# A change to a kernel

A Trainium2 kernel in raw Bass. Each change is traced through the code before it is run; then its result is given, and at the end why.

## The inputs

From the reference program:

~~~python
kernel_name = 'mk_gnn_preln_d2_gnn_r8_3f8e70'
~~~

The reference program's inputs, by name, type and shape:

~~~text
x: float32 [12500, 64]
src: int32 [212500]
dst: int32 [212500]
edge_attr_64: float32 [212500, 64]
L0_gnn_Wl: float32 [3, 64, 64]
L0_gnn_Wr: float32 [3, 64, 64]
L0_gnn_b: float32 [3, 64]
L1_gnn_W0: float32 [128, 64]
L1_gnn_b0: float32 [64]
L1_gnn_W1: float32 [64, 64]
L1_gnn_b1: float32 [64]
L1_gnn_W2: float32 [64, 64]
L1_gnn_b2: float32 [64]
~~~

## The kernel

This version passes the check below. Parts that the changes do not touch are left out, as marked.

~~~python
from contextlib import ExitStack
import concourse.bass as bass
from concourse import mybir
F32 = mybir.dt.float32
F16 = mybir.dt.float16
BF16 = mybir.dt.bfloat16
F8 = mybir.dt.float8e4
F8E5 = mybir.dt.float8e5
I32 = mybir.dt.int32
U8 = mybir.dt.uint8
U16 = mybir.dt.uint16
ALU = mybir.AluOpType
ACT = mybir.ActivationFunctionType
AX = mybir.AxisListType
N = 12500
E = 212500
D = 64
LAYERS = 3
EPS = 1e-5
GP = 125
GT = N // GP
GE = E // GP
P = 128
LO = 125
HI = N // LO
G = 5
NB = 26
DB = 375
BLOCK = DB + LO
SUBS = BLOCK // LO
SKEW = 3
DENSE = NB * DB
TILES_D = DENSE // LO
TILES_S = HI - TILES_D
NG = N // G
NT = NG // LO
DG = DB // G
HI2 = HI // 2
HALF = HI2 * G
COLS = HALF + G
NO_COL = 510
WORDS = HI2 * DB
TRI = 3
QUAD = 4
UNITS = DG // TRI
PER_GROUP = 5
BATCHES = UNITS // PER_GROUP
W = TRI * PER_GROUP
C_WORDS = 63
L_WORDS = 32
ONE_E5 = 0x3C
BYTE_STEP = 0x20
PS_SLOTS = 2
ROW = 425
ROWS = E // ROW
ROW_SLOTS = 13
HEADS = 4
EQ_SLOTS = 3
HT_SLOTS = 6
PARTS = ((0, 8), (8, 12), (12, 16))
COUNT_MAX = 15.5
A_SCALE = 512.0
LOW_SCALE = 2048.0
MAX_H = 60000.0
CHUNKS = 5
CHUNK = HI // CHUNKS
CHUNK_WORDS = WORDS // CHUNKS
SR = 17
NS = E // (LO * SR)
SPAN = 152
S_WORDS = SPAN // 4
SE_WORDS = N + SPAN
GC = TILES_S + 1
FIRST_S = NS - GC
SP_FIRST = DENSE - 2 * LO
# ... lines 76 to 85 stand in the diff
        def sb(name, shape, dt=F32, stack=ctx):
            return stack.enter_context(nc.sbuf_tensor(name, shape, dt))
        def pb(name, shape, dt=F32, stack=ctx):
            return stack.enter_context(nc.psum_tensor(name, shape, dt))
        def sem(name, stack=ctx):
            used.append(stack.enter_context(nc.semaphore(name)))
            return used[-1]
        def pool_dma_sem(name):
            return kept.enter_context(nc.semaphore(name))
        matrix = nc.dram_tensor("matrix", (NB, P, WORDS), U16).ap()
        h_T = [nc.dram_tensor(f"h_T{i}", (D, NB * BLOCK), F32).ap() for i in range(LAYERS)]
        rcnt_d = nc.dram_tensor("rcnt_d", (1, NB * BLOCK), F32).ap()
        rcnt_n = nc.dram_tensor("rcnt_n", (1, N), F32).ap()
        h_tab = [nc.dram_tensor(f"h_tab{i}", (N, 2 * D), F16).ap() for i in range(LAYERS)]
        H_all = [sb(f"H{i}", [P, HI, 2 * D], F16) for i in range(2)]
        H = [h[0:LO, :, :] for h in H_all]
        low = sb("low", [P, NG], F16)
        col = sb("col", [P, NG], F16)
        rel_word = sb("rel_word", [LO, NS * SR], U16)
        rel_value = sb("rel_value", [LO, NS * SR], BF16)
        base_i = sb("base_i", [1, NS], I32)
        base_sp = sb("base_sp", [1, GC], I32)
        gidx = sb("gidx", [P, GC * SR], I32)
        ident = sb("ident", [P, P])
        wl = sb("wl", [P, LAYERS, D])
        wr = sb("wr", [D + 1, LAYERS, D])
        w0a = sb("w0a", [P, D])
        w0v = sb("w0v", [D, D])
        w1 = sb("w1", [D, D])
        w2 = sb("w2", [D, D])
        b01 = sb("b01", [D, 2])
        b2_bc = sb("b2_bc", [LO, D])
        flags = sb("flags", [P, 4])
        ps_build = [pb(f"ps_build{i}", [P, 2, 512]) for i in range(PS_SLOTS)]
        ps_S = [pb(f"ps_S{i}", [P, 512]) for i in range(2)]
        ps_mix = pb("ps_mix", [P, 512])
        ps_turn = pb("ps_turn", [P, 512])
        constants = sem("constants")
        sp_turns, act_turns, pe_turns, pool_turns = sem("sp_turns"), sem("act_turns"), sem("pe_turns"), sem("pool_turns")
        def by_tile(a):
            return a.rearrange("(h p) d -> p h d", p=LO)
        with ExitStack() as part:
            def psb(name, shape, dt=F32):
                return sb("p_" + name, shape, dt, part)
            X = psb("X", [LO, HI, D])
            Y = psb("Y", [LO, HI, D])
            stat = psb("stat", [LO, 3, HI])
            heads_i = psb("heads_i", [LO, HEADS], I32)
            heads_f = psb("heads_f", [LO, HEADS])
            lim_all = psb("lim", [P, NG], U16)
            lim = lim_all[0:LO, :]
            ones = psb("ones", [1, P])
            ones_h = psb("ones_h", [P, 1], BF16)
            limit_i = psb("limit_i", [LO, NT], I32)
            limit = psb("limit", [LO, NT])
            turn_i = psb("turn_i", [1, 2, NB], I32)
            turn = psb("turn", [1, 2, NB])
            row_f = psb("row_f", [LO, NT])
            row_i = psb("row_i", [LO, NT], I32)
            begin_f = psb("begin_f", [LO, NT])
            begin_i = psb("begin_i", [LO, NT], I32)
            rows_all = psb("rows", [P, ROW_SLOTS, ROW], I32)
            rows = rows_all[0:LO, :, :]
            below = psb("below", [LO, 512])
            work = psb("work", [P, 3, NT, P])
# ... lines 151 to 337 left out
            def _(dve):
# ... lines 339 to 368 left out
                nc.vector.tensor_tensor(Y[:, :, :], X[:, :, :], m.unsqueeze(2).broadcast_to((LO, HI, D)),
# ... lines 370 to 377 left out
                nc.vector.tensor_tensor(Y[:, :, :], Y[:, :, :], v.unsqueeze(2).broadcast_to((LO, HI, D)), ALU.mult).then_inc(normed, 1)
# ... lines 379 to 433 left out
                    nc.vector.scalar_tensor_tensor(hi_f[:, at, :], hi_f[:, at, :], float(G), ok[:, at, :], ALU.mult, ALU.add).then_inc(c_ok, 1)
                source(0, *PARTS[0])
                dve.wait_ge(off_copied, len(fours(0, NT)))
                for f in range(G):
                    if f == EQ_SLOTS:
                        source(1, *PARTS[1])
                    if f >= EQ_SLOTS:
                        dve.wait_ge(counted_ok, f - EQ_SLOTS + 1)
                    nc.vector.tensor_scalar(equal[:, f % EQ_SLOTS, :], off_T, float(f), None, ALU.is_equal).then_inc(equal_ok, 1)
                dve.wait_ge(counted_ok, G)
                step(nc.vector.tensor_reduce(flags[0:LO, 0:1], ps_cnt, AX.X, ALU.add))
                step(nc.vector.tensor_scalar(cnt[:, :, :].rearrange("p t f -> p f t"), ps_cnt.rearrange("p (f t) -> p f t", f=G), 1.0, None, ALU.max))
                nc.vector.reciprocal(cnt[:, :, :], cnt[:, :, :]).then_inc(cnt_ok, 1)
                for k in range(2, len(PARTS)):
                    source(k, *PARTS[k])
        A0 = sb("A0", [P, WORDS + DB + 1], U16)
        A1S = sb("A1S", [P, SE_WORDS])
        A1 = A1S[:, :].bitcast(U16)
        def counts(a, q):
            row = a[0:LO, (q // 2) * DB:(q // 2 + 1) * DB].bitcast(F8)
            return row.rearrange("p (w b) -> p w b", b=2)[:, :, q % 2]
        def tile_of(q):
            return q // 2 + HI2 * (q % 2)
        rcb = sb("rcb", [P, BLOCK])
        hT_in = sb("hT_in", [D + 1, BLOCK])
        h_rows = sb("h_rows", [LO, SUBS, D])
        scaled = sb("scaled", [P, BLOCK])
        hT_out = hT_in[0:D, :]
        halves = sb("halves", [LO, SUBS, 2 * D], F16)
        big = sb("big", [LO, SUBS, D])
        top = sb("top", [LO, 2])
        S_sp = sb("S_sp", [P, SP_COLS])
        ramp_s = sb("ramp_s", [LO, SR, S_WORDS], U16)
        here_s = sb("here_s", [LO, SR, S_WORDS], U16)
        onehot_s = sb("onehot_s", [P, 3, SR, S_WORDS], I32)
        chunk_in = [[sem(f"chunk_in{l}_{c}") for c in range(CHUNKS)] for l in range(1, LAYERS)]
        def load_chunk(sp, l, t, c):
            at = slice(c * CHUNK_WORDS, (c + 1) * CHUNK_WORDS)
            sp.dma_start(A0[:, at], matrix[bass.ds(t, 1), :, at].rearrange("o p c -> (o p) c")).then_inc(chunk_in[l - 1][c], 16)
        def hold(eng, turns, sem_, value, *more):
            eng.wait_ge(sem_, value)
            for s_, v_ in more:
                eng.wait_ge(s_, v_)
            eng.sem_inc(turns, 1)
        def fixed(i):
            return isinstance(i, int)
        def has_sparse(j):
            return SKEW <= j < NB - 1 if fixed(j) else True
        def subs(j):
            return SUBS if has_sparse(j) else SUBS - 1
        def dense_rows(a, j):
            return a[bass.ds(j * DB, DB), :].rearrange("(k p) d -> p k d", p=LO)
        def sparse_rows(a, j):
            return a[bass.ds((j - SKEW) * LO + DENSE, LO), :]
        class Node:
            def __init__(self, layer, stack):
                def s(name):
                    return sem(f"{name}{layer}", stack)
                self.summed, self.scaled = s("summed"), s("scaled")
                self.in_, self.hT_in, self.mixed = s("node_in"), s("hT_in"), s("mixed")
                self.gath = [pool_dma_sem(f"gath{layer}_{i}") for i in range(2)]
                self.ghot, self.ghere, self.gsummed, self.gadded, self.gzero = (
                    s("ghot"), s("ghere"), s("gsummed"), s("gadded"), s("gzero"))
                if layer < LAYERS - 1:
                    self.acted, self.turned, self.high, self.resid, self.low, self.placed = (
# ... lines 499 to 510 stand in the diff
            pool.wait_ge(nd.gath[0], 16 * SR * ((GC + 1) // 2))
            pool.wait_ge(nd.gath[1], 16 * SR * (GC // 2))
        def gather_dve_hot(dve, nd, u, *free):
            at = bass.ds((u + (FIRST_S - 1)) * SR, SR)
            for s_, v_ in free:
                dve.wait_ge(s_, v_)
            if not (fixed(u) and u == 1):
                dve.wait_ge(nd.ghot, u - 1)
            nc.vector.tensor_tensor(here_s[:, :, :], ramp_s[:, :, :], rel_word[:, at].unsqueeze(2).broadcast_to((LO, SR, S_WORDS)),
                                    ALU.is_equal).then_inc(nd.ghere, 1)
            if not (fixed(u) and u == 1):
                dve.wait_ge(nd.gsummed, u - 1)
            dve.wait_ge(nd.ghere, u)
            nc.vector.tensor_tensor(onehot_s[0:LO, 2, :, :], here_s[:, :, :],
                                    rel_value[:, at].unsqueeze(2).broadcast_to((LO, SR, S_WORDS)), ALU.mult).then_inc(nd.ghot, 1)
        def gather_pe_sum(pe, nd, u, m, par, G2, to):
            slot = 1 - par
            more = [(nd.gath[slot], (m + par) * (16 * SR))]
            if not (fixed(u) and u == 1):
                more.append((nd.gadded, u - 1))
            hold(pe, pe_turns, nd.ghot, u, *more)
            for r in range(SR):
                last = nc.tensor.matmul(to, G2[slot][0:LO, 2 * D * r:2 * D * (r + 1)], onehot_s[0:LO, 2, r, :].bitcast(F8E5),
                                        start=r == 0, stop=r == SR - 1)
            last.then_inc(nd.gsummed, 1)
        def gather_dve_add(dve, nd, u, of):
            base = dve.value_load(base_sp[0:1, bass.ds(u - 1, 1)], min_val=0, max_val=SP_COLS - SPAN)
            at = S_sp[:, bass.ds(base, SPAN)]
            dve.wait_ge(nd.gsummed, u)
            if fixed(u) and u == 1:
                dve.wait_ge(nd.gzero, 1)
            nc.vector.tensor_tensor(at, at, of, ALU.add).then_inc(nd.gadded, 1)
            dve.wait_ge(nd.gadded, u)
        def node_pe_mix(pe, nd, l, j):
            hold(pe, pe_turns, nd.scaled, j + 1, (nd.hT_in, 16 * j + 16))
            for k in range(subs(j)):
                to, at = ps_mix[0:LO, D * k:D * (k + 1)], slice(LO * k, LO * (k + 1))
                nc.tensor.matmul(to, scaled[:, at], wl[:, l, :], start=True, stop=False)
                last = nc.tensor.matmul(to, hT_in[:, at], wr[:, l, :], start=False, stop=True)
            last.then_inc(nd.mixed, 1)
        def node_pe_turn(pe, nd, j):
            hold(pe, pe_turns, nd.acted, j + 1)
            for k in range(subs(j)):
                last = nc.tensor.transpose(ps_turn[0:D, LO * k:LO * (k + 1)], h_rows[:, k, :], ident[0:LO, 0:LO])
            last.then_inc(nd.turned, 1)
        def node_dve_scale(dve, nd, j, bank):
            dve.wait_ge(nd.in_, 16 * j + 16)
            dve.wait_ge(nd.summed, j + 1)
            dense = nc.vector.tensor_tensor(scaled[:, 0:DB], ps_S[bank][:, 0:DB], rcb[:, 0:DB], ALU.mult)
            if has_sparse(j):
                nc.vector.scalar_tensor_tensor(scaled[:, DB:BLOCK], S_sp[:, bass.ds((j - SKEW) * LO + (DENSE - SP_FIRST), LO)], 1.0 / A_SCALE,
                                               rcb[:, DB:BLOCK], ALU.mult, ALU.mult).then_inc(nd.scaled, 1)
            else:
                dense.then_inc(nd.scaled, 1)
        def node_act_relu(act, nd, j):
            n = subs(j)
            mixed = ps_mix[0:LO, 0:n * D].rearrange("p (k d) -> p k d", d=D)
            act.wait_ge(nd.mixed, j + 1)
            if not (fixed(j) and j == 0):
                act.wait_ge(nd.placed, j)
                act.wait_ge(nd.rows_d, j * 16)
            if not (fixed(j) and j <= SKEW):
                act.wait_ge(nd.rows_s, (j - SKEW) * 16)
            nc.scalar.activation(halves[:, 0:n, 0:D], mixed, ACT.Relu).then_inc(nd.high, 1)
            nc.scalar.activation(h_rows[:, 0:n, :], mixed, ACT.Relu).then_inc(nd.acted, 1)
# ... lines 576 to 622 left out
        with ExitStack() as part:
# ... lines 624 to 631 left out
            G2 = [of_tail(SR * 2 * D) for i in range(2)]
# ... lines 633 to 637 left out
            half_of = spare[:, 10 * DG:11 * DG].bitcast(F32)
            word_of = sb("word_of", [P, 2, DG], U16, part)
            rowmax = sb("rowmax", [P, NB], F32, part)
            def bs(name):
                return sem("b_" + name, part)
            ramp_ok, onehots, built, rows_ok = bs("ramp_ok"), bs("onehots"), bs("built"), bs("rows_ok")
            act_evacuated, dve_evacuated = bs("act_evacuated"), bs("dve_evacuated")
            code_step, here_step = bs("code_step"), bs("here_step")
            a_stored = [bs("a_stored0"), bs("a_stored1")]
            nd = Node(0, part)
            A = [A0[:, :], A1]
            windows = [p_[:, :, :].rearrange("p b (w c) -> p (b w) c", c=256)[:, 0:TRI, 0:COLS] for p_ in ps_build]
            countrow = [a[:, WORDS:WORDS + DB] for a in A]
            gsum = ps_mix[:, SUBS * D:SUBS * D + SPAN]
            block = part.enter_context(nc.Block())
            def turns(eng, body):
                for i in range(6):
                    body(i // 2, i % 2)
                with eng.Fori(3, NB // 2 - 1) as m:
                    body(m, 0)
                    body(m, 1)
                for i in range(NB - 2, NB + 2):
                    body(i // 2, i % 2)
            def does(i, lag):
                return 0 <= i - lag < NB if fixed(i) else True
            def has_chunk(i):
                return 1 <= i <= GC if fixed(i) else True
            def by_dve(k):
                return k % PER_GROUP == PER_GROUP - 1
            def evacuated_by(i, k):
                if by_dve(k):
                    return dve_evacuated, i * BATCHES + k // PER_GROUP + 1
                return act_evacuated, i * (UNITS - BATCHES) + k - k // PER_GROUP + 1
            def words_of(par, k):
                return A[par][:, 0:WORDS + DB].rearrange("p (h g f) -> p g h f", h=HI2 + 1, f=G)[:, TRI * k:TRI * (k + 1), :, :]
            def counted(par, k):
                return windows[(par + k) % PS_SLOTS].rearrange("p g (h f) -> p g h f", f=G)
            @block.sync
            def _(sp):
                def body(m, par):
                    i = m * 2 + par
                    if does(i, 1):
                        hold(sp, sp_turns, act_evacuated, i * (UNITS - BATCHES))
                        hold(sp, sp_turns, dve_evacuated, i * BATCHES)
                        for c in range(CHUNKS):
                            at = slice(c * CHUNK_WORDS, (c + 1) * CHUNK_WORDS)
                            sp.dma_start(matrix[bass.ds(i - 1, 1), :, at].rearrange("o p c -> (o p) c"),
                                         A[1 - par][:, at]).then_inc(a_stored[1 - par], 16)
                        node_sp_load(sp, nd, 0, i - 1)
                    if does(i, 2):
                        node_sp_rows(sp, nd, 0, i - 2)
                        node_sp_store(sp, nd, 0, i - 2)
                    if does(i, 1):
                        node_sp_load_turned(sp, nd, 0, i - 1)
                    if fixed(i) and i == NB:
                        sp.wait_ge(a_stored[0], 16 * CHUNKS * (NB // 2))
                        sp.wait_ge(nd.summed, NB - 1)
                        for c in range(CHUNKS):
                            load_chunk(sp, 1, 0, c)
                turns(sp, body)
                sp.wait_ge(a_stored[1], 16 * CHUNKS * (NB // 2))
                node_sp_all_stored(sp, nd)
            @block.gpsimd
            def _(pool):
                nc.gpsimd.iota(ramp[:, :, :], pattern=[[0, W], [1, C_WORDS]], base=0, channel_multiplier=0).then_inc(ramp_ok, 1)
# ... lines 703 to 709 stand in the diff
            def _(pe):
                pe.wait_ge(ramp_ok, 5)
                def body(m, par):
                    i = m * 2 + par
                    for k in range(UNITS):
                        if does(i, 0):
                            batch = k // PER_GROUP
                            slot = (par + batch) % 2
                            if k % PER_GROUP == 0:
                                hold(pe, pe_turns, onehots, i * BATCHES + batch + 1)
                            if k >= PS_SLOTS:
                                hold(pe, pe_turns, *evacuated_by(i, k - PS_SLOTS))
                            elif not (fixed(i) and i == 0):
                                hold(pe, pe_turns, *evacuated_by(i - 1, k + UNITS - PS_SLOTS))
                            for g in range(TRI):
                                w = k % PER_GROUP * TRI + g
                                last = nc.tensor.matmul(windows[(par + k) % PS_SLOTS][:, g, :], onehot_l[:, slot, w, :].bitcast(F8E5),
                                                        onehot_c[:, slot, w, :].bitcast(F8E5)[:, 0:COLS], start=True, stop=True)
                            last.then_inc(built, 1)
                        if does(i, 1):
                            if k == 0:
                                more = [(nd.scaled, i - 2)] if not (fixed(i) and i < 3) else []
                                hold(pe, pe_turns, act_evacuated, i * (UNITS - BATCHES), (dve_evacuated, i * BATCHES), *more)
                            for q in range(QUAD * k, QUAD * k + QUAD):
                                last = nc.tensor.matmul(ps_S[1 - par][:, 0:DB], H[0][:, tile_of(q), :], counts(A[1 - par], q),
                                                        start=q == 0, stop=q == HI - 1)
                                if q == HI - 1:
                                    last.then_inc(nd.summed, 1)
                        if does(i, 2) and k == 4:
                            node_pe_mix(pe, nd, 0, i - 2)
                        if does(i, 2) and k == 9:
                            node_pe_turn(pe, nd, i - 2)
                        if has_chunk(i) and k == 20:
                            gather_pe_sum(pe, nd, i, m, par, G2, gsum)
                turns(pe, body)
            @block.scalar
            def _(act):
                def body(m, par):
                    i = m * 2 + par
                    for k in range(UNITS):
                        if does(i, 0) and not by_dve(k):
                            more = []
                            if k == 0 and not (fixed(i) and i < 2):
                                more = [(nd.summed, i - 1)]
                                more.append((rows_ok, i - 1))
                                more.append((a_stored[par], (i - par) * (8 * CHUNKS)))
                            hold(act, act_turns, built, i * UNITS + k + 1, *more)
                            nc.scalar.activation(words_of(par, k), counted(par, k), ACT.Copy).then_inc(act_evacuated, 1)
                        if does(i, 2) and k == 5:
                            node_act_relu(act, nd, i - 2)
                        if does(i, 2) and k == 11:
                            node_act_low(act, nd, i - 2)
                            node_act_turn(act, nd, i - 2)
                turns(act, body)
            @block.vector
            def _(dve):
                nc.vector.memset(hT_in[D:D + 1, :], 1.0).then_inc(ramp_ok, 1)
                dve.wait_ge(ramp_ok, 5)
                def code(i):
                    at = bass.ds(i * DG, DG)
                    def step(ins, k):
                        ins.then_inc(code_step, 1)
                        dve.wait_ge(code_step, i * 8 + k)
                    if not (fixed(i) and i == 0):
                        dve.wait_ge(onehots, i * BATCHES)
# ... lines 775 to 782 left out
                def batch_of(i, b, slot):
                    n = i * BATCHES + b
                    at = slice(b * W, (b + 1) * W)
                    if not (fixed(i) and i == 0 and b < 2):
                        dve.wait_ge(built, (n - 1) * PER_GROUP)
# ... lines 788 to 801 left out
                def body(m, par):
                    i = m * 2 + par
                    for b in range(BATCHES):
# ... lines 805 to 811 left out
                        if does(i, 1) and b == 0:
                            dve.wait_ge(act_evacuated, i * (UNITS - BATCHES))
# ... lines 814 to 823 left out
                        if does(i, 0):
                            k = b * PER_GROUP + PER_GROUP - 1
                            dve.wait_ge(built, i * UNITS + k + 1)
# ... lines 827 to 837 left out
        G2 = [low[:, 0:SR * 2 * D], col[:, 0:SR * 2 * D]]
# ... lines 839 to 842 left out
        ps_sum = [ps_build[1][:, k, 0:SPAN] for k in range(2)]
        gsum = ps_build[0][:, 1, 0:SPAN]
        class Chunk:
            def __init__(self, half, slot, shift):
                self.half, self.slot, self.shift, self.e = half, slot, shift, half * 2 + slot
                self.s = (self.e + FIRST_E) % NS if fixed(half) else self.e + shift
                self.early = fixed(half) and half == 0
            def act_fetch(self, act):
                rows_ = attr.rearrange("(s p r) d -> s p r d", p=LO, r=SR)[bass.ds(self.s, 1), :, :, :].rearrange("o p r d -> (o p) r d")
                act.dma_start(edges[0:DMA_P, self.slot, :, :], rows_[0:DMA_P, :, :]).then_inc(edges_in[self.slot], 16)
                act.dma_start(edges[DMA_P:LO, self.slot, :, :], rows_[DMA_P:LO, :, :]).then_inc(edges_in[self.slot], 16)
            def act_high(self, act):
                act.wait_ge(edges_in[self.slot], (self.half + 1) * 32)
                if not self.early:
                    act.wait_ge(esummed, self.e - 1)
                nc.scalar.activation(edge_halves[:, self.slot, :, 0:D], edges[:, self.slot, :, :], ACT.Copy).then_inc(ehigh, 1)
            def act_low(self, act):
                act.wait_ge(eresid, self.e + 1)
                nc.scalar.activation(edge_halves[:, self.slot, :, D:2 * D], edges[:, self.slot, :, :], ACT.Copy,
                                     scale=LOW_SCALE).then_inc(esplit, 1)
                act.wait_ge(esplit, self.e + 1)
                if not (fixed(self.e) and self.e + 2 >= NS):
                    Chunk(self.half + 1, self.slot, self.shift).act_fetch(act)
            def dve_hot(self, dve, *free):
                at = bass.ds(self.s * SR, SR)
                dve.wait_ge(edges_in[self.slot], (self.half + 1) * 32)
                nc.vector.tensor_reduce(emax[:, bass.ds(self.s, 1)], edges[:, self.slot, :, :], AX.XY, ALU.max,
                                        apply_absolute_value=True).then_inc(emaxed, 1)
                if not (fixed(self.e) and self.e == 0):
                    dve.wait_ge(hot, self.e)
                for s_, v_ in free:
                    dve.wait_ge(s_, v_)
                nc.vector.tensor_tensor(here_s[:, :, :], ramp_s[:, :, :], rel_word[:, at].unsqueeze(2).broadcast_to((LO, SR, S_WORDS)),
                                        ALU.is_equal).then_inc(ehere, 1)
                dve.wait_ge(emaxed, self.e + 1)
                dve.wait_ge(ehigh, self.e + 1)
                nc.vector.tensor_tensor(edges[:, self.slot, :, :], edges[:, self.slot, :, :], edge_halves[:, self.slot, :, 0:D],
                                        ALU.subtract).then_inc(eresid, 1)
                if not self.early:
                    dve.wait_ge(esummed, self.e - 1)
                dve.wait_ge(ehere, self.e + 1)
                nc.vector.tensor_tensor(onehot_s[0:LO, self.slot, :, :], here_s[:, :, :],
                                        rel_value[:, at].unsqueeze(2).broadcast_to((LO, SR, S_WORDS)), ALU.mult).then_inc(hot, 1)
            def pe_sum(self, pe):
                waits = [(esplit, self.e + 1)]
                if not self.early:
                    waits.append((eadded, self.e - 1))
                hold(pe, pe_turns, hot, self.e + 1, *waits)
                for r in range(SR):
                    last = nc.tensor.matmul(ps_sum[self.slot], edge_halves[:, self.slot, r, :], onehot_s[0:LO, self.slot, r, :].bitcast(F8E5),
                                            start=r == 0, stop=r == SR - 1)
                last.then_inc(esummed, 1)
            def dve_add(self, dve):
                base = dve.value_load(base_i[0:1, bass.ds(self.s, 1)], min_val=0, max_val=N - 1)
                at = SE[:, bass.ds(base, SPAN)]
                dve.wait_ge(esummed, self.e + 1)
                if self.early and self.slot == 0:
                    dve.wait_ge(zeroed, 1)
                nc.vector.tensor_tensor(at, at, ps_sum[self.slot], ALU.add).then_inc(eadded, 1)
                dve.wait_ge(eadded, self.e + 1)
        def layer(l):
            last_layer = l == LAYERS - 1
            with ExitStack() as part:
                def ls(name):
                    return sem(f"l{l}_{name}", part)
                def lsb(name, shape, dt=F32):
# ... lines 909 to 914 stand in the diff
                    rest = H_all[1][:, :, :].rearrange("p h d -> p (h d)").bitcast(F32)
                    spare = rest[0:LO, :]
                    x1, xc, sq, x1b, result, x_in = [spare[:, SUBS * D * k:SUBS * D * (k + 1)].rearrange("p (k d) -> p k d", d=D) for k in range(6)]
                    h2T, y0, y1 = [spare[0:D, 2 * BLOCK + BLOCK * k:3 * BLOCK + BLOCK * k] for k in range(2, 5)]
                    agg = rest[:, 7 * BLOCK:8 * BLOCK]
                    x_ok, xs_ok, aggd, x1_ok, centred, squared, varied, rooted, normed, turned2, h2_ok = (
                        ls("x_ok"), ls("xs_ok"), ls("aggd"), ls("x1_ok"), ls("centred"), ls("squared"), ls("varied"), ls("rooted"),
                        ls("normed"), ls("turned2"), ls("h2_ok"))
                    p0, y0_ok, p1, y1_ok, p2, x1b_ok, out_ok, out_d, out_s, step = (
                        ls("p0"), ls("y0_ok"), ls("p1"), ls("y1_ok"), ls("p2"), ls("x1b_ok"), ls("out_ok"),
                        ls("out_d"), ls("out_s"), ls("step"))
                block = part.enter_context(nc.Block())
                turn0 = (l - 1) * NB
                def turns(eng, body):
                    for i in range(6):
                        body(i // 2, i % 2)
                    if last_layer:
                        with eng.Fori(3, LATE_TURNS // 2 - 1) as m:
                            body(m, 0, FIRST_E - NS)
                            body(m, 1, FIRST_E - NS)
                        after = LATE_TURNS - 2
                    else:
                        with eng.Fori(3, (NS - FIRST_E) // 4 - 1) as m:
                            body(m, 0, FIRST_E)
                            body(m, 1, FIRST_E)
                        body((NS - FIRST_E) // 4 - 1, 0)
                        body((NS - FIRST_E) // 4 - 1, 1)
                        with eng.Fori((NS - FIRST_E) // 4, NB // 2 - 1) as m:
                            body(m, 0, FIRST_E - NS)
                            body(m, 1, FIRST_E - NS)
                        after = NB - 2
                    for i in range(after, NB + 1):
                        body(i // 2, i % 2)
                def multiplies(u):
                    return u < NB if fixed(u) else True
                def has_node(u):
                    return u >= 1 if fixed(u) else True
                def has_gather(u):
                    return 1 <= u <= GC if fixed(u) else True
                def edges_of(m, par, shift_):
                    u = m * 2 + par
                    if fixed(u) and not 0 <= u < (LATE_TURNS if last_layer else NB):
                        return []
                    return [Chunk(u + turn0, k, shift_) for k in range(2)]
                def edges_ahead(m, par, shift_):
                    now = edges_of(m, par, shift_)
                    then = edges_of(m, 1, shift_) if par == 0 else edges_of(m + 1, 0, shift_)
                    return (now[1:], then[:1])
                @block.sync
                def _(sp):
                    if last_layer:
                        sp.wait_ge(zeroed, 1)
                    def body(m, par, shift_=0):
                        u = m * 2 + par
                        def chunk(c):
                            if fixed(u) and u >= NB - 1:
                                if not last_layer and u == NB - 1:
                                    sp.wait_ge(consumed[c], NB)
                                    load_chunk(sp, l + 1, 0, c)
                                return
                            hold(sp, sp_turns, consumed[c], u + 1)
                            load_chunk(sp, l, u + 1, c)
                        chunk(0)
                        if has_node(u) and last_layer:
                            hold(sp, sp_turns, x1_ok, u)
                        if multiplies(u):
                            node_sp_load(sp, nd, l, u)
                            if last_layer:
                                sp.dma_start(x_in[:, 0:SUBS - 1, :], dense_rows(x, u)).then_inc(x_ok, 16)
                                if has_sparse(u):
                                    sp.dma_start(x_in[:, SUBS - 1, :], sparse_rows(x, u)).then_inc(xs_ok, 16)
                            if last_layer or not has_node(u):
                                node_sp_load_turned(sp, nd, l, u)
                        chunk(1)
                        if has_node(u) and not last_layer:
                            node_sp_rows(sp, nd, l, u - 1)
                        chunk(2)
                        if has_node(u) and not last_layer:
                            node_sp_store(sp, nd, l, u - 1)
                        chunk(3)
                        if multiplies(u) and has_node(u) and not last_layer:
                            node_sp_load_turned(sp, nd, l, u)
                        chunk(4)
                        if has_node(u) and last_layer:
                            hold(sp, sp_turns, out_ok, u)
                            sp.dma_start(dense_rows(out, u - 1), result[:, 0:SUBS - 1, :]).then_inc(out_d, 16)
                            if has_sparse(u - 1):
                                sp.dma_start(sparse_rows(out, u - 1), result[:, SUBS - 1, :]).then_inc(out_s, 16)
                    turns(sp, body)
                    if last_layer:
                        sp.wait_ge(out_d, 16 * NB)
                        sp.wait_ge(out_s, 16 * TILES_S)
                    else:
                        node_sp_all_stored(sp, nd)
                @block.gpsimd
# ... lines 1010 to 1016 stand in the diff
                        u = m * 2 + bank
                        at = dict(zip((50, 86) if fixed(u) and u == 0 else (30, 84) if last_layer else (12, 60), edges_of(m, bank, shift_)))
                        j = u - 1
                        for h in range(HI):
                            c = h // CHUNK
                            if multiplies(u):
                                if h == 0 and not (fixed(u) and u < 2):
                                    hold(pe, pe_turns, nd.scaled, u - 1)
                                if h % CHUNK == 0:
                                    hold(pe, pe_turns, loaded[c], u * 16 + 16)
                                last = nc.tensor.matmul(ps_S[bank][:, 0:DB], H[l % 2][:, tile_of(h), :], counts(A0[:, :], h),
                                                        start=h == 0, stop=h == HI - 1)
                                if h % CHUNK == CHUNK - 1 and h < HI - 1:
# ... lines 1030 to 1035 stand in the diff
                                gather_pe_sum(pe, nd, u, m, bank, G2, gsum)
                            if not has_node(u):
                                continue
                            n = subs(j)
                            if h == (14 if last_layer else 20):
                                node_pe_mix(pe, nd, l, j)
                            if h == 52 and not last_layer:
                                node_pe_turn(pe, nd, j)
                            if last_layer:
                                if h == 58:
                                    hold(pe, pe_turns, normed, u)
                                    for k in range(n):
                                        last2 = nc.tensor.transpose(ps_turn[0:D, LO * k:LO * (k + 1)], xc[:, k, :], ident[0:LO, 0:LO])
                                    last2.then_inc(turned2, 1)
                                if h == 66:
                                    hold(pe, pe_turns, h2_ok, u, (aggd, u))
                                    nc.tensor.matmul(ps_build[0][0:D, 0, 0:n * LO], w0a[:, :], agg[:, 0:n * LO], start=True, stop=False)
                                    nc.tensor.matmul(ps_build[0][0:D, 0, 0:n * LO], w0v[:, :], h2T[:, 0:n * LO], start=False, stop=True).then_inc(p0, 1)
                                if h == 78:
                                    hold(pe, pe_turns, y0_ok, u)
                                    nc.tensor.matmul(ps_build[0][0:D, 0, 0:n * LO], w1[:, :], y0[:, 0:n * LO], start=True, stop=True).then_inc(p1, 1)
                                if h == 90:
                                    hold(pe, pe_turns, y1_ok, u)
                                    for k in range(n):
                                        last2 = nc.tensor.matmul(ps_mix[0:LO, D * (SUBS + k):D * (SUBS + k + 1)], y1[:, LO * k:LO * (k + 1)], w2[:, :],
                                                                 start=True, stop=True)
                                    last2.then_inc(p2, 1)
                    turns(pe, body)
                @block.scalar
                def _(act):
                    first = Chunk(turn0, 0, 0)
                    if not last_layer:
                        first.act_fetch(act)
                        Chunk(turn0, 1, 0).act_fetch(act)
                    first.act_high(act)
                    first.act_low(act)
                    def body(m, par, shift_=0):
                        u = m * 2 + par
                        j = u - 1
                        second, next_ = edges_ahead(m, par, shift_)
                        if not last_layer:
                            for c in second:
                                c.act_high(act)
                            for c in second:
                                c.act_low(act)
                            if has_node(u):
                                node_act_relu(act, nd, j)
                                node_act_low(act, nd, j)
                            for c in next_:
                                c.act_high(act)
                            if has_node(u):
                                node_act_turn(act, nd, j)
                            for c in next_:
                                c.act_low(act)
                            return
                        if has_node(u):
                            n = subs(j)
                            act.wait_ge(centred, u)
                            nc.scalar.activation(sq[:, 0:n, :], xc[:, 0:n, :], ACT.Square).then_inc(squared, 1)
                            act.wait_ge(varied, u)
                            nc.scalar.activation(st[:, 1, 0:n], st[:, 1, 0:n], ACT.Sqrt).then_inc(rooted, 1)
                        for c in second:
                            c.act_high(act)
                        if has_node(u):
                            act.wait_ge(turned2, u)
                            nc.scalar.activation(h2T[:, 0:n * LO], ps_turn[0:D, 0:n * LO], ACT.Relu).then_inc(h2_ok, 1)
# ... lines 1102 to 1531 left out
~~~

## The check

Each version is built for the chip and then run in the instruction-level simulator with its race detector on. The run must end, and the outputs must be finite and agree with the reference within bounds. A version can fail by a data race, a semaphore race, a deadlock, NaN or inf, wrong values, a read of memory that it has not written, or a refusal by the build. The simulator fills memory that was never written with NaN and refuses most reads of bytes that still belong to an earlier tile. The race detector takes semaphore waits and drains, with what follows from them, as order. Queue order serves between TensorE's matmuls and transposes, except in the row-tile case below; on another engine it does not order a compute instruction's write after an earlier compute instruction's read, whatever the distance. It also counts as data races, when nothing orders them, two engines on one PSUM bank and 32-partition quadrant, reads included; two matmuls from different row tiles of one tiling mode into one bank and quadrant; and two Pool instructions in which different Q7 cores both read or both write the same 16 partitions, the cores being counted from each operand's start partition. A wait on an engine's compute instruction covers its earlier compute instructions. Most reads of SBUF or PSUM bytes last written under another tensor's name are refused, padding included.

## Change 1, to the kernel above

~~~diff
--- before.py
+++ after.py
@@ -76,10 +76,12 @@
 SP_COLS = N - SP_FIRST + SPAN
 FIRST_E = FIRST_S - 1
 LATE = 2
+PACED = tuple(6 * r for r in range(1, SR))
 EARLY_ALL = 2 * NB
 LATE_TURNS = (NS - EARLY_ALL) // LATE
 DMA_P = 112
 assert HEADS * LO * ROW == E and NO_COL % G == 0 and NT * LO * G == N and PARTS[-1][1] * LO >= NB * DG
+assert all(h % CHUNK != CHUNK - 1 and h < HI - 1 for h in PACED)
 assert LO * SR * NS == E and TILES_S == NB - 1 - SKEW and ROW * ROWS == E
 def dense_path(nc, x, src, dst, attr, Wl, Wr, b, W0, b0, W1, b1, W2, b2, out, verdict, used, kept):
     with ExitStack() as ctx:
@@ -499,12 +501,14 @@
                         s("acted"), s("turned"), s("high"), s("resid"), s("low"), s("placed"))
                     self.step, self.copied, self.stored, self.rows_d, self.rows_s = (
                         s("node_step"), s("copied"), s("stored"), s("rows_d"), s("rows_s"))
-        def gather_pool(pool, nd, l, G2):
+        def gather_pool(pool, nd, l, G2, pace):
             nc.gpsimd.memset(S_sp[:, :], 0.0).then_inc(nd.gzero, 1)
             for g in range(GC):
                 if g >= 2:
                     pool.wait_ge(nd.gsummed, g - 1)
                 for r in range(SR):
+                    if r >= 1:
+                        pool.wait_ge(*pace(g, r))
                     nc.gpsimd.indirect_dma_start(
                         out=G2[g % 2][:, 2 * D * r:2 * D * (r + 1)], out_offset=None, in_=h_tab[l][:, :],
                         in_offset=bass.IndirectOffsetOnAxis(ap=gidx[:, SR * g + r:SR * g + r + 1], axis=0)).then_inc(nd.gath[g % 2], 16)
@@ -703,7 +707,7 @@
                 nc.gpsimd.iota(ramp_s[:, :, :], pattern=[[0, SR], [1, S_WORDS]], base=0, channel_multiplier=0).then_inc(ramp_ok, 1)
                 nc.gpsimd.memset(onehot_c[:, :, :, C_WORDS:C_WORDS + 1], ONE_E5).then_inc(ramp_ok, 1)
                 nc.gpsimd.memset(base[:, 1, :], ONE_E5).then_inc(ramp_ok, 1)
-                gather_pool(pool, nd, 0, G2)
+                gather_pool(pool, nd, 0, G2, lambda g, r: (built, g * UNITS + r * UNITS // SR))
                 for s_ in prep_sems:
                     pool.sem_clear(s_)
             @block.tensor
@@ -909,6 +913,7 @@
                     return sb(f"l{l}_{name}", shape, dt, part)
                 loaded = chunk_in[l - 1]
                 nd = Node(l, part)
+                through = ls("through")
                 consumed = [ls(f"consumed{c}") for c in range(CHUNKS - 1)] + [nd.summed]
                 if last_layer:
                     st = lsb("st", [LO, 3, SUBS])
@@ -1010,7 +1015,7 @@
                 def _(pool):
                     if not last_layer:
                         nc.gpsimd.memset(A1S[:, :], 0.0).then_inc(zeroed, 1)
-                    gather_pool(pool, nd, l, G2)
+                    gather_pool(pool, nd, l, G2, lambda g, r: (through, g * (SR - 1) + r))
                 @block.tensor
                 def _(pe):
                     def body(m, bank, shift_=0):
@@ -1030,6 +1035,8 @@
                                     last.then_inc(consumed[c], 1)
                                 if h == HI - 1:
                                     last.then_inc(nd.summed, 1)
+                                if h in PACED:
+                                    last.then_inc(through, 1)
                             if h in at:
                                 at[h].pe_sum(pe)
                             if has_gather(u) and h == (97 if last_layer else 92):
~~~

### Trace

1. Hunk by hunk.
   - Constants: `PACED = (6, 12, ..., 96)`, sixteen values, plus an assert over `CHUNK` and `HI`.
   - `gather_pool` takes `pace` and, for `r >= 1`, Pool waits on `pace(g, r)` before each indirect DMA into `G2[g % 2]`.
   - Layer 0 passes `(built, g * UNITS + r * UNITS // SR)`.
   - Each later layer makes a semaphore `through`.
   - Later layers pass `(through, g * (SR - 1) + r)`.
   - The PE body adds `last.then_inc(through, 1)` at `h in PACED`.
   - No buffer, bank or shape changes.

2. Constants. HI = 12500/125 = 100 and CHUNK = 20. NB = 26, SKEW = 3, so TILES_S = 22 and GC = 23. DG = 75 and UNITS = 25. SR = 17. NS = 212500/2125 = 100, FIRST_S = 77, FIRST_E = 76, LATE_TURNS = (100 - 52)/2 = 24. `PACED` uses SR, and the assert uses CHUNK and HI; all are assigned higher up. The paced values are all even, while the forbidden residue is 19 modulo 20, and the largest is 96 < 99. The assert is true.

3. Could one matmul now carry two increments? `consumed[c]` is attached at h = 19, 39, 59, 79, and `nd.summed` at h = 99. `through` is attached at 6, 12, ..., 96. The sets are disjoint, so each matmul carries at most one. `last` at that point is the matmul just issued, because the new lines stand inside `if multiplies(u)` and before `at[h].pe_sum(pe)`, which has its own local `last`.

4. Layer 0 counts. `built` is incremented once per k by PE, 25 per turn, for turns 0 to 25, so its total is 650. Pool's waits are:
   - g = 0, r = 1: 25//17 = 1; r = 16: 400//17 = 23.
   - g = 10: 251 up to 273.
   - g = 22: 551 up to 573.

   The last is below 650, so every threshold is reached if PE runs. Gather g is therefore fully issued once turn g has passed k = 22.

5. Does PE wait for a gather that itself waits for PE? `gather_pe_sum` runs at turn u, k = 20, and needs gather u - 1.
   - Turn 1 (m = 0, par = 1): slot 0, threshold (0 + 1) * 272 = 272, which is gather 0's 17 DMAs of 16. They need `built` up to 23, posted in turn 0.
   - Turn 2 (m = 1, par = 0): slot 1, threshold 272, gather 1, needing `built` 48; turn 1 posts its k = 22 unit after the k = 20 sum of gather 0. No cycle, since that sum needs only gather 0.
   - Turn 23 (m = 11, par = 1): slot 0, 12 * 272 = 3264, gather 22, needing 573, posted in turn 22.

   Within one turn, the k = 20 sum precedes the units that release the tail of that turn's gather, but that sum wants only the preceding gather. The older wait `gsummed >= g - 1` is satisfied by turn g - 1. No circular dependency arises here.

6. Startup in layer 0. PE begins with `pe.wait_ge(ramp_ok, 5)`. Pool's four increments (two iotas, two memsets) stand before the `gather_pool` call; the fifth comes from DVE's `hT_in` memset. `nd.gzero` is also posted before any paced wait. So Pool blocked at g = 0, r = 1 withholds nothing that PE's first unit needs from it. The lines that build DVE's onehots are partly left out; those printed wait on `onehots`, `built` and `code_step`.

7. Later layers' counts. `through` gets 16 increments in each turn with `multiplies(u)`, u = 0 to 25, total 416. Pool waits 1 to 16 for g = 0, 161 to 176 for g = 10, and 353 to 368 for g = 22. Sums sit at h = 92 (layer 1) or 97 (last layer) of turn u and require gather u - 1, whose last threshold is (u - 1) * 16 + 16, posted at h = 96 of turn u - 1. In layer 1, the h = 92 sum comes before that turn's h = 96 increment, but that increment serves gather u, not u - 1. The sum is not blocked.

8. Does each turn run exactly once, so that the total is right?
   - Layer 1: static 0 to 5, Fori m = 3 to 4, static m = 5, Fori m = 6 to 11, then 24 to 26.
   - Last layer: static 0 to 5, Fori m = 3 to 10 (turns 6 to 21), then 22 to 26.

   Turn 26 has `multiplies` false and adds nothing. Inside a Fori, `multiplies` returns True. Since h is a Python index, `h in PACED` is decided at build time. All 26 turns count.

9. Startup in later layers. Turn 0, h = 6 waits for `loaded[0]`, which depends on SP loads rather than on any gather. The first `pe_sum` calls of turn 0 (at h = 50 and 86) need edges. `dve_add` needs `zeroed`, and that memset precedes `gather_pool` in layer 1. The last layer's SP wait on `zeroed` is also met by it. S_sp's zeroing posts `gzero` ahead of the paced waits. No new dependency reaches back to Pool.

10. Could the altered pacing expose G2? Gather g overwrites slot g % 2, last read by the sum of gather g - 2, at turn g - 1. `pool.wait_ge(nd.gsummed, g - 1)` remains before r = 0, and later r follow in Pool's issue order after it. Reads wait for the full 272 multiple; gather g + 2 on the same semaphore cannot start before gather g has been summed, so no early increments fill the count. The new waits only delay writes.

11. Semaphore race? `built` and `through` are each incremented by PE alone, and their values rise monotonically; TensorE matmuls complete in program order, as the Trainium skill states, so a value identifies one matmul. Increments 369 to 416 have no waiter, but their matmuls precede the h = 99 matmul that posts `summed`, and a wait on that covers earlier PE work. `through` is allocated in `part` with `consumed` and released along with it. How released semaphores are cleared is in left-out lines. `built` stays open while layer 0's Pool body runs; `prep_sems` is defined in unseen lines, but the printed `built` is created later, in this part.

12. Build limits. Only one semaphore is added in a live layer. `pool.wait_ge` with Python integers is the same form as the `gsummed` wait, and `*pace(g, r)` unpacks a pair. Both printed callers pass four positional arguments plus the function.

13. Weighing. The riskiest piece is the feedback from PE to Pool to PE. It is closed by the one-turn lag: gather u - 1 needs only turn u - 1's counts (573 of 650, 368 of 416). Data ordering is still held by `gsummed` and `gath`. The remaining doubt lies in the unseen semaphore handling at block ends. The forecast is a pass.

Verdict before the run: it passes the check (chance of passing: 90 in 100).

### Result

The version passed the check. It also gave the right result on a Trainium2 chip.

## Why change 1 passed

A near version failed with a semaphore race:

~~~text
SemaphoreRace: Pool (I-1411) waits for semaphore $191 gath0_0 >= 16, which can be met by Pool (I-1402) (incremented it to 16) and also by Pool (I-1408) (incremented it to 48): on hardware the wait may pass after either.
~~~

From that version to this one (the hunks that bear on the fault; 3 others are left out):

~~~diff
--- before.py
+++ after.py
@@ -507,8 +508,6 @@
                     pool.wait_ge(nd.gsummed, g - 1)
                 for r in range(SR):
-                    if r >= ON_WAY:
-                        pool.wait_ge(nd.gath[g % 2], 16 * (SR * (g // 2) + r - ON_WAY + 1))
-                    elif g >= 1:
-                        pool.wait_ge(nd.gath[(g - 1) % 2], 16 * (SR * ((g - 1) // 2) + SR + r - ON_WAY + 1))
+                    if r >= 1:
+                        pool.wait_ge(*pace(g, r))
                     nc.gpsimd.indirect_dma_start(
                         out=G2[g % 2][:, 2 * D * r:2 * D * (r + 1)], out_offset=None, in_=h_tab[l][:, :],
@@ -709,5 +708,5 @@
                 nc.gpsimd.memset(onehot_c[:, :, :, C_WORDS:C_WORDS + 1], ONE_E5).then_inc(ramp_ok, 1)
                 nc.gpsimd.memset(base[:, 1, :], ONE_E5).then_inc(ramp_ok, 1)
-                gather_pool(pool, nd, 0, G2)
+                gather_pool(pool, nd, 0, G2, lambda g, r: (built, g * UNITS + r * UNITS // SR))
                 for s_ in prep_sems:
                     pool.sem_clear(s_)
@@ -1016,5 +1016,5 @@
                     if not last_layer:
                         nc.gpsimd.memset(A1S[:, :], 0.0).then_inc(zeroed, 1)
-                    gather_pool(pool, nd, l, G2)
+                    gather_pool(pool, nd, l, G2, lambda g, r: (through, g * (SR - 1) + r))
                 @block.tensor
                 def _(pe):
@@ -1036,4 +1036,6 @@
                                 if h == HI - 1:
                                     last.then_inc(nd.summed, 1)
+                                if h in PACED:
+                                    last.then_inc(through, 1)
                             if h in at:
                                 at[h].pe_sum(pe)
~~~

The paced DMAs still share one semaphore per slot: 17 of a gather increment `nd.gath[g % 2]`, finishing in any order. A wait for the full total is unambiguous; a wait for less is so only if each increment that it does not count is ordered after the wait or after the increments that it counts.

The near version waited on a part of it. The value of `ON_WAY` is not printed, but the message's 16 and 48 fit 3. For g = 0, r = 3 its `16 * (SR * (g // 2) + r - ON_WAY + 1)` is then 16, while the DMAs of r = 0, 1 and 2 are in flight. The message says `gath0_0 >= 16` can be met by I-1402 (to 16) and by I-1408 (to 48). The Trainium skill's DMA page gives the rule: two DMAs in flight on one semaphore can fill the count before the first has landed.

Here `pool.wait_ge(*pace(g, r))` waits on `built` or `through`, which TensorE matmuls alone increment, and these complete in program order. The remaining `gath` waits ask for whole gathers: 272 needs all 17, and `pool.wait_ge(nd.gsummed, g - 1)` keeps the slot's next gather out until then.

The new loop from Pool to PE and back does not close: the sum in turn u needs gather u - 1, whose last thresholds (573 of 650, 368 of 416 at g = 22) are posted in turn u - 1. The near version on a chip: not run.

The trace in hindsight. The forecast was right. Steps 10 and 11 close the semaphore risk: full multiples of 272 with `gsummed` ahead of slot reuse, and pacing counts from PE alone. Steps 5 and 7 close the deadlock risk by the one-turn lag; 573 of 650 and 368 of 416 recount correctly.



Step 13 ranks the PE feedback as riskiest, though the near run failed at the pacing semaphore, which step 11 had covered. Steps 6 and 11 left DVE's unseen onehot lines, `prep_sems` and the clearing of released semaphores open; the passing run settles these for the checker, and the chip result was also right.

To carry over. When a change throttles DMAs that share a completion semaphore, check that no wait asks for a partial count while an increment that it does not count is ordered neither after the wait nor after the increments that it counts. If the pace comes from another engine, check that the consumer needs only counts posted before it blocks.
